# A change to a kernel

A Trainium2 kernel in raw Bass. Each change is traced through the code before it is run; then its result is given, and at the end why.

## The inputs

From the reference program:

~~~python
kernel_name = 'mk_hybrid_d1_jaxref_r8_807b40'
~~~

The reference program's inputs, by name, type and shape:

~~~text
L0_attn_a_x: float32 [2, 2048, 128]
L0_attn_a_w_qkv: float32 [128, 3072]
L0_attn_a_w_conv: float32 [16, 1, 13, 1]
L0_attn_a_w_fc: float32 [1024, 128]
L0_attn_a_b_fc: float32 [128]
L0_attn_b_W_attn: float32 [128, 384]
L0_attn_b_b_attn: float32 [384]
L0_attn_b_W_proj: float32 [128, 128]
L0_attn_b_b_proj: float32 [128]
L0_ffn_w_gate: float32 [352, 128]
L0_ffn_w_up: float32 [352, 128]
L0_ffn_w_down: float32 [128, 352]
~~~

## The kernel

This version passes the check below. Parts that the changes do not touch are left out, as marked.

~~~python
from contextlib import ExitStack
import concourse.bass as bass
from concourse import mybir
F32 = mybir.dt.float32
BF16 = mybir.dt.bfloat16
ALU = mybir.AluOpType
ACT = mybir.ActivationFunctionType
AX = mybir.AxisListType.X
P = 128
B, N = 2, 2048
NT = N // P
TILES = B * NT
H, DH, M = 16, 64, 32
SEG = N // M
HM = H * M
KW = 13
HALO = KW // 2
WO = 114
WI = WO + 2 * HALO
NW = 3
GRP = NW * WO
NG = -(-N // GRP)
NPAD = NG * GRP + 2 * HALO
HG = 4
U = HG * B
CH = H * DH // P
ITERS = 6
WN = NW * NG
LEAD = 2 * ITERS
F = 352
NWT = 6 * P + F
FK = (P, P, F - 2 * P)
BLK = 16
PN = TILES // 2
QN = TILES // 4
FILL = 4
HB, D = 16, 8
QD = 4
# ... lines 39 to 45 left out
FRONT_A, FRONT_B, SCORE_BANK, STATE_BANK, NUM_BANK = 7, 0, 1, 5, 6
ATT_FILL = {13: -4, 19: -3, 25: -2, 31: -1}
# ... lines 48 to 54 stand in the diff
            return ctx.enter_context(nc.sbuf_tensor(name, shape, dt))
        class Signals(dict):
# ... lines 57 to 59 left out
        s = Signals()
        def need(eng, name, value):
# ... lines 62 to 72 stand in the diff
        def part(n):
            used[0] += n
            return arena[:, used[0] - n:used[0]]
        AT = arena[:, :].rearrange("p (g n) -> p g n", g=HG)
        a_bd, aT_bd, wqkvT = (arena[:, k:k + n].rearrange("p (u c) -> p u c", c=P) for k, n in
                              ((NW * GRP, U * P), (NW * GRP + U * P, U * P), (B * NG * GRP, 3 * CH * P)))
        xn_store = sb("XN", [P, TILES * P])
        XN = xn_store[:, :].rearrange("p (t c) -> p t c", c=P)
        xnt = sb("xnt", [P, B * NPAD])
        XNT = xnt[:, :].rearrange("p (b n) -> p b n", b=B)
        xT = [xnt[:, k * QD * P:(k + 1) * QD * P].rearrange("p (k c) -> p k c", k=QD) for k in range(2)]
        hT = [xnt[:, (8 + 6 * k) * P:(14 + 6 * k) * P].rearrange("p (k c n) -> p k c n", k=2, c=3) for k in range(2)]
# ... lines 85 to 90 stand in the diff
        valid = sb("valid", [WI, NG * NW])
        xl = sb("xl", [P, B, M])
        G1_store = sb("G1", [P, B * HM])
# ... lines 94 to 100 stand in the diff
        a2_store = sb("a2", [P, U * M])
        a2 = a2_store[:, :].rearrange("p (u m) -> p u m", m=M)
        a2s = sb("a2s", [P, 5, U])
        small = sb("small", [P, 4])
        row = sb("row", [1, 4])
        ones = sb("ones", [1, P])
        zT_store = sb("zT", [P, U * P])
        zT = zT_store[:, :].rearrange("p (u c) -> p u c", u=U)
        hquant = [t[:, 0:2 * F].rearrange("p (k n) -> p k n", k=2) for t in (band_store, zT_store)]
        kI = sb("kI", [P, 3, P])
        late = sb("late", [P, 3 * U * P])
        y3, y3T, W3 = (late[:, k * U * P:(k + 1) * U * P].rearrange("p (u c) -> p u c", u=U) for k in range(3))
# ... lines 113 to 119 stand in the diff
        xquant = A1[:, 2 * QD * P:3 * QD * P].rearrange("p (k c) -> p k c", k=QD)
        hmoved = [S1[:, k * 2 * F:(k + 1) * 2 * F] for k in range(2)]
        S1v, A1v = (t[0:WI, :].rearrange("p (w n) -> p w n", w=NW) for t in (S1, A1))
        r1 = sb("r1", [WI, 4, NW * H])
        wn, wq = S1[:, 0:NWT], A1[:, 0:NWT]
        kv, prod = late[:, 0:NWT], late[:, NWT:2 * NWT]
        wguT = sb("wguT", [P, 2 * F])
        wdT = sb("wdT", [P, 3, P])
# ... lines 128 to 136 left out
        bias_qk = sb("bias_qk", [P, 4])
        wproj = xn_store[:, 4 * P:5 * P]
        bproj = xn_store[:, 5 * P:6 * P]
        tri = xn_store[:, 6 * P:7 * P]
# ... lines 141 to 147 stand in the diff
        phq, phk, kcum, qn = ([part(QW) for _ in range(2)] for _ in range(4))
# ... lines 149 to 154 left out
        qbd = [t[:, :].rearrange("p (h t) -> p h t", t=QW) for t in (wqkv, qbd1)]
        vbd = [t[:, 0:QD * HB * VW].rearrange("p (k n) -> p k n", k=QD) for t in (early0, early1)]
        ps = ctx.enter_context(nc.psum_tensor("ps", [P, 8, 512], F32))
# ... lines 158 to 163 stand in the diff
            return 3 if w < LEAD - 2 else 4 + w % 2
# ... lines 165 to 174 left out
        def lin_states(n):
            return n - n // NT if n > 0 else 0
        block = ctx.enter_context(nc.Block())
# ... lines 178 to 199 stand in the diff
            sp.dma_start(wattn[:, :], wattn_d).then_inc(s["b_loaded"], 16)
            for k in range(2):
                sp.dma_start(bias_qk[:, k:k + 1], battn_d[k * P:(k + 1) * P].rearrange("(p a) -> p a", a=1)).then_inc(s["b_loaded"], 16)
            sp.dma_start(bias_v[:, :], battn_d[2 * P:3 * P].rearrange("(a n) -> a n", a=1).to_broadcast([P, P])).then_inc(s["b_loaded"], 16)
            sp.dma_start(wproj[:, :], wproj_d).then_inc(s["b_loaded"], 16)
            sp.dma_start(bproj[:, :], bproj_d.rearrange("(a n) -> a n", a=1).to_broadcast([P, P])).then_inc(s["b_loaded"], 16)
            ov = out_d.rearrange("b (t p) c -> p (b t) c", p=P)
            for k in range(QN):
                sp.wait_ge(s["f_x_done"], ffn_pairs(1, 2 * k + 2))
                sp.dma_start(ov[:, QD * k:QD * (k + 1), :], X[:, QD * k:QD * (k + 1), :]).then_inc(s["stored"], 16)
            sp.wait_ge(s["stored"], 16 * QN)
        @block.gpsimd
        def _(g):
            tt = nc.gpsimd.tensor_tensor
            def blocks(t):
                return t.rearrange("p (k j) -> p k j", j=BLK)
            def ffn(p):
                def quantise_x(q):
# ... lines 218 to 220 left out
                    tt(out=xgrid, in0=xmoved, in1=xoff[:, :], op=ALU.subtract).then_inc(s["fx_grid"], 1)
                    g.wait_ge(s["fx_grid"], n + 1)
                    need(g, "fx_T", n)
                    tt(out=blocks(xquant.rearrange("p k c -> p (k c)")), in0=blocks(xgrid),
                       in1=xblk[:, 2, :].unsqueeze(2).broadcast_to([P, QD * P // BLK, BLK]), op=ALU.mult).then_inc(s["fx_quant"], 1)
                def quantise_h(r):
# ... lines 227 to 229 left out
                    tt(out=hgrid, in0=hmoved[k], in1=hoff[k][:, :], op=ALU.subtract).then_inc(s["fh_grid"], 1)
                    g.wait_ge(s["fh_grid"], n + 1)
                    need(g, "fh_T", n - 1)
                    tt(out=blocks(hquant[k].rearrange("p k n -> p (k n)")), in0=blocks(hgrid),
                       in1=hblk[k][:, 2, :].unsqueeze(2).broadcast_to([P, 2 * F // BLK, BLK]), op=ALU.mult).then_inc(s["fh_quant"], 1)
# ... lines 235 to 245 left out
            for b in range(B):
                g.memset(XNT[:, b, 0:HALO], 0.0)
                g.memset(XNT[:, b, HALO + N:NPAD], 0.0)
# ... lines 249 to 256 stand in the diff
            def layernorm_moments(p, q):
                g.wait_ge(s["stats_done"], p * TILES + (q + 1) * QD)
                tiles = slice(q * QD, (q + 1) * QD)
                def const(k):
                    return lnc[:, k:k + 1].broadcast_to([P, QD])
                steps = ((0, mv[:, tiles, 1], const(0), ALU.add), (1, ln[:, 0, tiles], const(1), ALU.pow),
                         (2, mv[:, tiles, 0], const(2), ALU.mult), (3, ln[:, 2, tiles], ln[:, 1, tiles], ALU.mult))
                for k, (o, i0, i1, op) in enumerate(steps):
                    if k in (1, 3):
                        g.wait_ge(s["moment_step"], p * TILES + q * QD + k)
# ... lines 267 to 284 stand in the diff
                g.wait_ge(s["s1_scale"], w + 1)
                need(g, "conv_done", w - NW + 1)
# ... lines 287 to 294 stand in the diff
            def lin_bias(q):
                g.wait_ge(s["lin_xb_done"], q + 1)
                tt(out=X[:, q * QD:(q + 1) * QD, :], in0=X[:, q * QD:(q + 1) * QD, :],
                   in1=bproj[:, :].unsqueeze(1).broadcast_to([P, QD, P]), op=ALU.add).then_inc(s["lin_bias_added"], 1)
# ... lines 299 to 301 left out
            def lin_qk(q):
                g.wait_ge(s["lin_kcum_done"], q + 1)
                need(g, "lin_den_done", q)
                tt(out=qk, in0=phq[q % 2], in1=kcum[q % 2], op=ALU.mult).then_inc(s["lin_qk_done"], 1)
# ... lines 306 to 351 left out
        def _(a):
            act = nc.scalar.activation
# ... lines 354 to 391 stand in the diff
            def att1_copy(w):
                a.wait_ge(s["conv_done"], w + 1)
                act(AT[:, :, w * WO:(w + 1) * WO], ps[:, conv_bank(w), 0:HG * WO].rearrange("p (g n) -> p g n", g=HG),
# ... lines 395 to 400 stand in the diff
                    att1_copy(2 * i - 2)
# ... lines 402 to 413 left out
            def att3_copies(n):
                for k in (1, 3):
                    a.wait_ge(s["p3T_done"], 4 * n + k + 1)
                    act(P3T[:, 4 * k:4 * k + 4, :], banks(5, 1, P), ACT.Copy).then_inc(s["p3T_copied_act"], 1)
            def att3_value(n):
# ... lines 419 to 425 stand in the diff
                    att1_exp(w - 1)
# ... lines 427 to 439 left out
            for k, t in enumerate((y3T, Fv, W3)):
                a.wait_ge(s["w3_done"], k + 1)
                act(t[:, :, :], banks(2 * k, 2, P), ACT.Copy).then_inc(s["w3_copied"], 1)
            def ffn(p):
                def normalise(q):
                    n = ffn_quads(p, q)
                    a.wait_ge(s["moment_step"], (p + p + 1) * TILES + (q + 1) * QD)
                    need(a, "fx_moved", n)
                    for k in range(QD):
                        t = q * QD + k
                        last = act(ps[:, X_BANK, k * P:(k + 1) * P], X[:, t, :], ACT.Identity, scale=rstd[:, t:t + 1],
                                   bias=shift[:, t:t + 1])
# ... lines 452 to 561 left out
            for n in range(TILES):
# ... lines 563 to 577 left out
                if n == 27:
                    a.wait_ge(s["lin_qn_done"], QN)
# ... lines 580 to 585 left out
        def _(v):
            tt, ts, stt = nc.vector.tensor_tensor, nc.vector.tensor_scalar, nc.vector.scalar_tensor_tensor
            reduce, copy, recip = nc.vector.tensor_reduce, nc.vector.tensor_copy, nc.vector.reciprocal
            def tile_stats(p, t):
# ... lines 590 to 611 stand in the diff
            v.wait_ge(s["w_chain"], 2)
            recip(out=blk[:, 1, :], in_=blk[:, 2, :]).then_inc(s["w_chain"], 1)
# ... lines 614 to 668 stand in the diff
                return r1[:, k, w % NW * H:(w % NW + 1) * H]
            def att1_shift(w):
                scores = att1_heads(ps[0:WI, score_bank(w), :])
                v.wait_ge(s["s1_done"], w + 1)
                reduce(out=att1_row(0, w), in_=scores, axis=AX, op=ALU.max).then_inc(s["s1_max"], 1)
# ... lines 674 to 677 left out
            def att1_sum(w):
                v.wait_ge(s["s1_exp"], w + 1)
                reduce(out=att1_row(1, w), in_=att1_heads(S1v[:, w % NW, :]), axis=AX, op=ALU.add).then_inc(s["s1_sum"], 1)
# ... lines 681 to 683 left out
                if edge:
                    v.wait_ge(s["s1_recip"], w // WN * 2 + w % WN // (WN - 1) + 1)
                    ts(out=att1_row(3, w), in0=att1_row(2, w), scalar1=valid[:, w % WN:w % WN + 1], scalar2=None,
                       op0=ALU.mult).then_inc(s["s1_scale"], 1)
            def newton_first(i):
                for hf in range(2):
                    v.wait_ge(s["y_copied"], 2 * i + hf + 1)
                    tt(out=t1[:, 4 * hf:4 * hf + 4, :], in0=kI[:, 0, :].unsqueeze(1).broadcast_to([P, 4, P]),
                       in1=y[:, 4 * hf:4 * hf + 4, :], op=ALU.subtract).then_inc(s["poly0"], 1)
            def newton_poly(i, stage, done):
                for hf in range(2):
                    v.wait_ge(s[done], 2 * i + hf + 1)
                    tt(out=t1[:, 4 * hf:4 * hf + 4, :], in0=kI[:, stage, :].unsqueeze(1).broadcast_to([P, 4, P]),
                       in1=banks(4 + hf, 1, P), op=ALU.subtract).then_inc(s[f"poly{stage}"], 1)
# ... lines 698 to 738 left out
            def ffn(p):
# ... lines 740 to 743 left out
                def scale(name, b, largest, n, free):
# ... lines 745 to 843 left out
            def lin_v(q):
# ... lines 845 to 847 left out
                tt(out=vbd[q % 2].rearrange("p k (h w) -> p k h w", w=VW)[:, :, :, 0:D],
                   in0=ps[:, FRONT_B, :].rearrange("p (k h j) -> p k h j", k=QD, j=D),
                   in1=bias_v[:, :].rearrange("p (h j) -> p h j", j=D).unsqueeze(1).broadcast_to([P, QD, HB, D]),
                   op=ALU.add).then_inc(s["lin_v_copied"], 1)
            def lin_den(q):
                v.wait_ge(s["lin_den_done"], q + 1)
                ts(out=den, in0=ps[:, FRONT_B, 0:QD * HB].rearrange("p (k h) -> p k h", h=HB), scalar1=1e-6, scalar2=None,
                   op0=ALU.add).then_inc(s["lin_den_copied"], 1)
# ... lines 856 to 858 left out
            def lin_qbd(q):
                v.wait_ge(s["lin_rdenT_done"], q + 1)
                need(v, "lin_num_done", (q - 1) * QD)
                tt(out=qn[q % 2], in0=ps[:, FRONT_A, :], in1=phq[q % 2], op=ALU.mult).then_inc(s["lin_qn_done"], 1)
# ... lines 863 to 866 left out
            def lin_mask(n):
                v.wait_ge(s["lin_s01_done"], n + 1)
                need(v, "lin_num_done", n - 1)
                tt(out=masked[n % 2][:, 0:8, :], in0=psf[:, SCORE_BANK * QW:(SCORE_BANK + 2) * QW].rearrange("p (h t) -> p h t", t=P),
                   in1=tri[:, :].unsqueeze(1).broadcast_to([P, 8, P]), op=ALU.mult).then_inc(s["lin_masked_dve"], 1)
            def lin_state(n):
                v.wait_ge(s["lin_state_added"], lin_states(n + 1))
                need(v, "lin_num_done", n)
                tt(out=state[(n + 1) % 2], in0=ps[:, STATE_BANK, 0:P], in1=blockmask[:, :], op=ALU.mult).then_inc(s["lin_state_copied"], 1)
            def lin_out(n):
                v.wait_ge(s["lin_proj_done"], n + 1)
                v.wait_ge(s["lin_bias_added"], n // QD + 1)
                tt(out=X[:, n, :], in0=ps[:, NUM_BANK, 0:P], in1=X[:, n, :], op=ALU.add).then_inc(s["lin_x_done"], 1)
# ... lines 880 to 887 stand in the diff
                    tile_stats(1, n - 1)
# ... lines 889 to 892 left out
            for r in range(PN + 3):
                step0(r)
                if r == 14:
                    v.wait_ge(s["b_loaded"], 16 * 8)
                    v.wait_ge(s["vbd_zeroed"], 2)
                    ts(out=bias_qk[:, 2:4], in0=bias_qk[:, 0:2], scalar1=1.0, scalar2=None, op0=ALU.add).then_inc(s["lin_bias_qk"], 1)
# ... lines 899 to 933 left out
                step1(r)
# ... lines 935 to 997 stand in the diff
                              start=True, stop=True)
                last.then_inc(s[name], 1)
# ... lines 1000 to 1004 left out
            def att1_conv(w):
                pe.wait_ge(s["a1_done"], w + 1)
                need(pe, "conv_copied", w if w < LEAD - 2 else w - 1)
                for g in range(HG):
                    for c in range(4):
                        h = 4 * g + c
                        last = mm(ps[32 * c:32 * c + 32, conv_bank(w), g * WO:(g + 1) * WO], A1v[:, w % NW, h * M:(h + 1) * M],
# ... lines 1012 to 1017 stand in the diff
            def newton_y(i):
                for hf in range(2):
                    pe.wait_ge(s["poly2"], 2 * i + hf + 1)
                    product(0, y, t1, hf, "Y_done")
            def newton_zT(i):
# ... lines 1023 to 1032 stand in the diff
                if i > 0:
                    att1_conv(2 * i - 2)
# ... lines 1035 to 1279 left out
def kernel(**inputs):
# ... lines 1281 to 1284 left out
    qkv = w["L0_attn_a_w_qkv"]
    taps = w["L0_attn_a_w_conv"].reshape(H, KW)
    band = np.zeros((WI, H, WO), taps.dtype)
    for t in range(KW):
        for m in range(WO):
            band[m + t, :, m] = taps[:, t]
    eye = np.eye(P, dtype=np.float32)
    token = np.arange(NG * NW)[None, :] * WO - HALO + np.arange(WI)[:, None]
    blockmask = np.kron(np.eye(HB), np.ones((D, D)))
# ... lines 1294 to 1303 stand in the diff
        "centre": np.eye(WI, WO, -HALO, dtype=np.float32),
        "valid": ((token >= 0) & (token < N)).astype(np.float32),
# ... lines 1306 to 1310 left out
    build(nc, out_d=out, **args)
    r = run_bass_kernel_spmd(nc, [{f"in_{k}": a for k, a in arrays.items()}], core_ids=[0])
    return r.results[0]["out"]
~~~

## The check

Each version is built for the chip and then run in the instruction-level simulator with its race detector on. The run must end, and the outputs must be finite and agree with the reference within bounds. A version can fail by a data race, a semaphore race, a deadlock, NaN or inf, wrong values, a read of memory that it has not written, or a refusal by the build. The simulator fills memory that was never written with NaN and refuses most reads of bytes that still belong to an earlier tile.

## Change 1, to the kernel above

~~~diff
--- before.py
+++ after.py
@@ -48,7 +48,7 @@
 LIN_FILL = {28: -4, 29: -3, 30: -2, 31: -1}
 TIE = 1.0 - 2.0 ** -23
 SQ = (RND / 6.0) ** 0.5
-def build(nc, x_d, wqkv_d, wqkvT_d, band_d, wfc_d, bfc_d, wattn_d, battn_d, wproj_d, bproj_d,
+def build(nc, x_d, wqkvT_d, band_d, wfc_d, bfc_d, wattn_d, battn_d, wproj_d, bproj_d,
           wg_d, wu_d, wd_d, eye_d, scaled_eye_d, tri_d, blockmask_d, headones_d, rowhead_d, valid_d, centre_d, out_d):
     with ExitStack() as ctx:
         def sb(name, shape, dt=F32):
@@ -62,11 +62,13 @@
             if not (isinstance(value, int) and value <= 0):
                 eng.wait_ge(s[name], value)
         X = sb("X", [P, TILES, P])
-        eye = sb("eye", [P, P])
+        eye_store = sb("eye", [P, P + 2])
+        eye = eye_store[:, 0:P]
         stats = sb("stats", [P, TILES, 6])
         mv = sb("mv", [P, TILES, 2])
         ln = sb("ln", [P, 4, TILES])
-        lnc = sb("lnc", [P, 4])
+        lnc = sb("lnc", [P, 5])
+        one = lnc[:, 4:5]
         rstd, shift = ln[:, 1, :], ln[:, 3, :]
         arena = sb("arena", [P, HG * B * NG * GRP])
         used = [0]
@@ -85,6 +87,7 @@
         sil = [xnt[:, 20 * P + k * F:20 * P + (k + 1) * F] for k in range(4)]
         wqkv, qbd1 = sb("wqkv", [P, 2 * H * DH]), sb("qbd1", [P, HR * QW])
         P3, P3T = qbd1[:, :], wqkv[:, :].rearrange("p (t c) -> p t c", c=P)
+        qkM, kqM = (t[:, :].rearrange("p (h c) -> p h c", h=H) for t in (qbd1, wqkv))
         bfc = sb("bfc", [P, P])
         band_store = sb("band", [P, H * WO])
         band = band_store[0:WI, :].rearrange("p (h n) -> p h n", h=H)
@@ -94,7 +97,6 @@
         G1 = G1_store[:, :].rearrange("p (b n) -> p b n", b=B)
         hgrid = G1_store[:, 0:2 * F]
         early0, early1 = sb("early0", [P, 3 * CH * P]), sb("early1", [P, 3 * CH * P])
-        qbd_in, kbd_in = (early0[:, k * CH * P:(k + 1) * CH * P].rearrange("p (c b m) -> p c b m", c=CH, b=B) for k in range(2))
         wfc = early0[:, 2 * CH * P:].rearrange("p (c n) -> p c n", c=CH)
         Mh = early1[:, 0:H * P].rearrange("p (h n) -> p h n", h=H)
         G3 = early1[:, H * P:].rearrange("p (b n) -> p b n", b=B)
@@ -113,7 +115,7 @@
         centre = late[0:WI, 2 * NWT:2 * NWT + WO]
         m3 = sb("m3", [P, 3, B])
         Fv = y3
-        z, y, t1 = y3, y3T, W3
+        y, t1 = y3T, W3
         S1 = sb("S1", [P, NW * HM])
         A1 = sb("A1", [P, NW * HM])
         xmoved, xgrid = (A1[:, k * QD * P:(k + 1) * QD * P] for k in range(2))
@@ -141,7 +143,6 @@
         blockmask = xn_store[:, 7 * P:8 * P]
         headones = sb("headones", [P, HB])
         rowhead = sb("rowhead", [P, HR])
-        one = sb("one", [P, 1])
         used[0] = 0
         xb = part(QW).rearrange("p (k c) -> p k c", c=P)
         xbT, eq, ek, qk = (part(QW) for _ in range(4))
@@ -158,6 +159,10 @@
         psf = ps[:, :, :].rearrange("p a b -> p (a b)")
         def banks(k, n, width):
             return psf[:, k * 512:(k + n) * 512].rearrange("p (u n) -> p u n", n=width)
+        def quad_banks(q):
+            return banks(2 * (q % 2), 2, 2 * P)
+        def pair_bank(g):
+            return 4 + g % 4
         def score_bank(w):
             return 2 if w < LEAD else 7
         def conv_bank(w):
@@ -178,22 +183,36 @@
         @block.sync
         def _(sp):
             xv = x_d.rearrange("b (t p) c -> p (b t) c", p=P)
-            for q in range(TILES // QD):
+            def load_x(q):
                 sp.dma_start(X[:, q * QD:(q + 1) * QD, :], xv[:, q * QD:(q + 1) * QD, :]).then_inc(s[f"x_loaded{q}"], 16)
+            def load_qk(half):
+                for k in range(2):
+                    c = k * CH + half * CH // 2
+                    sp.dma_start(wqkvT[:, c:c + CH // 2, :],
+                                 wqkvT_d[c * P:(c + CH // 2) * P, :].rearrange("(c p) n -> p c n", p=P)).then_inc(s[f"qk_loaded{half}"], 16)
+            load_x(0)
+            sp.dma_start(eye_store[:, :], eye_d).then_inc(s["eye_loaded"], 16)
+            load_x(1)
+            load_x(2)
+            load_qk(0)
+            load_x(3)
+            load_x(4)
+            load_qk(1)
+            for q in range(5, QN):
+                load_x(q)
             sp.wait_ge(s["wn_zeroed"], 1)
             for j, w in enumerate((wg_d, wu_d)):
                 sp.dma_start(wn[:, 3 * j * P:(3 * j + 2) * P].rearrange("p (c n) -> p c n", n=P),
                              w[0:2 * P, :].rearrange("(c p) n -> p c n", p=P)).then_inc(s["ffn_loaded"], 16)
                 sp.dma_start(wn[0:FK[2], (3 * j + 2) * P:(3 * j + 3) * P], w[2 * P:F, :]).then_inc(s["ffn_loaded"], 16)
             sp.dma_start(wn[:, 6 * P:NWT], wd_d).then_inc(s["ffn_loaded"], 16)
-            for t, d in ((eye, eye_d), (kI, scaled_eye_d), (valid, valid_d), (headones, headones_d), (rowhead, rowhead_d),
-                         (centre, centre_d)):
+            sp.dma_start(band[:, :, :], band_d).then_inc(s["band_loaded"], 16)
+            sp.dma_start(centre, centre_d).then_inc(s["band_loaded"], 16)
+            sp.dma_start(wqkvT[:, 2 * CH:, :], wqkvT_d[2 * CH * P:, :].rearrange("(c p) n -> p c n", p=P)).then_inc(s["a_loaded"], 16)
+            sp.dma_start(wfc[:, :, :], wfc_d.rearrange("(c p) n -> p c n", p=P)).then_inc(s["a_loaded"], 16)
+            for t, d in ((kI, scaled_eye_d), (valid, valid_d), (headones, headones_d), (rowhead, rowhead_d)):
                 sp.dma_start(t[tuple(slice(None) for _ in t.shape)], d).then_inc(s["consts_loaded"], 16)
-            sp.dma_start(wqkv[:, :], wqkv_d[:, 0:2 * H * DH]).then_inc(s["a_loaded"], 16)
-            sp.dma_start(wqkvT, wqkvT_d.rearrange("(c p) n -> p c n", p=P)).then_inc(s["a_loaded"], 16)
-            sp.dma_start(wfc[:, :, :], wfc_d.rearrange("(c p) n -> p c n", p=P)).then_inc(s["a_loaded"], 16)
-            sp.dma_start(bfc[:, :], bfc_d.rearrange("(a n) -> a n", a=1).to_broadcast([P, P])).then_inc(s["a_loaded"], 16)
-            sp.dma_start(band[:, :, :], band_d).then_inc(s["a_loaded"], 16)
+            sp.dma_start(bfc[:, :], bfc_d.rearrange("(a n) -> a n", a=1).to_broadcast([P, P])).then_inc(s["bfc_loaded"], 16)
             sp.wait_ge(s["av_done"], U)
             for t, d in ((tri, tri_d), (blockmask, blockmask_d)):
                 sp.dma_start(t, d).then_inc(s["b_loaded"], 16)
@@ -249,8 +268,6 @@
             for k, c in enumerate((1e-5, -0.5, -1.0, RND * 4.0 / 3.0)):
                 g.memset(lnc[:, k:k + 1], c)
             g.memset(ones[:, :], 1.0)
-            g.memset(qbd_in, 0.0)
-            g.memset(kbd_in, 0.0)
             g.memset(a_bd, 0.0)
             g.memset(one[:, :], 1.0).then_inc(s["filled"], 1)
             g.wait_ge(s["filled"], 1)
@@ -267,18 +284,14 @@
                     tt(out=ln[:, o, tiles], in0=i0, in1=i1, op=op).then_inc(s["moment_step"], 1)
             for q in range(TILES // QD):
                 layernorm_moments(0, q)
+            g.wait_ge(s["band_loaded"], 16 * 2)
+            tt(out=band[:, :, :], in0=band[:, :, :], in1=centre[:, :].unsqueeze(1).broadcast_to([WI, H, WO]),
+               op=ALU.add).then_inc(s["band_done"], 1)
             g.wait_ge(s["w_chain"], 6)
             tt(out=wn, in0=prod, in1=offset[:, :], op=ALU.subtract).then_inc(s["w_grid"], 1)
             g.wait_ge(s["w_grid"], 1)
             tt(out=blocks(wq), in0=blocks(wn), in1=blk[:, 2, :].unsqueeze(2).broadcast_to([P, NWT // BLK, BLK]),
                op=ALU.mult).then_inc(s["w_quant"], 1)
-            g.wait_ge(s["a_loaded"], 16 * 5)
-            g.wait_ge(s["consts_loaded"], 16 * 6)
-            tt(out=band[:, :, :], in0=band[:, :, :], in1=centre[:, :].unsqueeze(1).broadcast_to([WI, H, WO]),
-               op=ALU.add).then_inc(s["band_done"], 1)
-            g.wait_ge(s["xn_done"], TILES)
-            tt(out=X[:, :, :], in0=X[:, :, :], in1=bfc[:, :].unsqueeze(1).broadcast_to([P, TILES, P]),
-               op=ALU.add).then_inc(s["bfc_added"], 1)
             g.wait_ge(s["mh_done"], 2)
             g.memset(vbd[0], 0.0).then_inc(s["vbd_zeroed"], 1)
             def att1_scale(w):
@@ -287,8 +300,15 @@
                 tt(out=A1v[:, w % NW, :].rearrange("p (h m) -> p h m", m=M), in0=S1v[:, w % NW, :].rearrange("p (h m) -> p h m", m=M),
                    in1=r1[:, 3, w % NW * H:(w % NW + 1) * H].unsqueeze(2).broadcast_to([WI, H, M]),
                    op=ALU.mult).then_inc(s["a1_done"], 1)
+            def bfc_add(q):
+                tt(out=X[:, q * QD:(q + 1) * QD, :], in0=X[:, q * QD:(q + 1) * QD, :],
+                   in1=bfc[:, :].unsqueeze(1).broadcast_to([P, QD, P]), op=ALU.add).then_inc(s["bfc_added"], 1)
+            g.wait_ge(s["wT_done"], 1)
+            g.wait_ge(s["bfc_loaded"], 16)
             for w in range(B * WN):
                 att1_scale(w)
+                if w >= LEAD and w % NW == 0:
+                    bfc_add((w - LEAD) // NW)
             g.wait_ge(s["w3_done"], 2)
             g.memset(vbd[1], 0.0).then_inc(s["vbd_zeroed"], 1)
             (step0, finish0), (step1, _) = ffn(0), ffn(1)
@@ -354,38 +374,60 @@
             def held(name, value):
                 a.wait_ge(s[name], value)
                 a.nop(nofuse=True)
-            for k in range(TILES // 4):
-                a.wait_ge(s["xnT_done"], 4 * k + 4)
-                b, t = divmod(4 * k, NT)
-                act(XNT[:, b, HALO + t * P:HALO + (t + 4) * P], ps[:, k % 2, :], ACT.Copy).then_inc(s["xnT_copied"], 1)
+            def normalise_tiles(q):
+                a.wait_ge(s["moment_step"], (q + 1) * QD)
+                for t in range(q * QD, q * QD + 3):
+                    last = act(XN[:, t, :], X[:, t, :], ACT.Identity, scale=rstd[:, t:t + 1], bias=shift[:, t:t + 1])
+                last.then_inc(s["xn_act"], 1)
+            def xnT_copy(q):
+                b, t = divmod(q * QD, NT)
+                a.wait_ge(s["xnT_done"], q + 1)
+                if q == QN - 1:
+                    a.wait_ge(s["xl_copied"], QN)
+                act(XNT[:, b, HALO + t * P:HALO + (t + QD) * P].rearrange("p (k c) -> p k c", c=P), quad_banks(q)[:, :, 0:P],
+                    ACT.Copy).then_inc(s["xnT_copied"], 1)
+            def product_copy(t, g):
+                a.wait_ge(s["pairs_done"], g + 1)
+                act(t[:, g % 4 * 4:g % 4 * 4 + 4, :], banks(pair_bank(g), 1, P), ACT.Copy).then_inc(s["pairs_copied_act"], 1)
+            def g_copy(t, k, bank):
+                a.wait_ge(s["g_done"], k + 1)
+                act(t[:, :, k % 2 * HM // 2:(k % 2 + 1) * HM // 2].rearrange("p b (h m) -> p b h m", m=M),
+                    ps[:, bank, :].rearrange("p (h b m) -> p b h m", b=B, m=M), ACT.Copy,
+                    scale=DH ** -0.5 / SEG).then_inc(s["g_copied"], 1)
+            for q in range(QN):
+                normalise_tiles(q)
+                if q > 0:
+                    xnT_copy(q - 1)
+                if q in (5, 7):
+                    product_copy(kqM, q - 4)
+            xnT_copy(QN - 1)
+            product_copy(qkM, 5)
             a.wait_ge(s["w_chain"], 4)
             act(offset[:, 0:NWT], kv[:, 0:NWT], ACT.Abs, scale=RND).then_inc(s["w_abs"], 1)
-            a.wait_ge(s["wT_done"], 1)
-            act(wguT[:, :].rearrange("p (g n) -> p g n", g=2), ps[:, 2:4, 0:F], ACT.Copy)
-            act(wdT[:, 0:2, :], ps[:, 4, 0:2 * P].rearrange("p (c n) -> p c n", n=P), ACT.Copy)
-            act(wdT[0:FK[2], 2, :], ps[0:FK[2], 4, 2 * P:3 * P], ACT.Copy).then_inc(s["wT_copied"], 1)
-            a.wait_ge(s["filled"], 1)
-            for k, (t, c) in enumerate(((qbd_in, DH ** -0.5 / SEG), (kbd_in, 1.0 / SEG))):
-                a.wait_ge(s["landmarks_done"], k + 1)
-                act(t[0:DH, :, :, 0:M], ps[0:DH, 5 + k, :].rearrange("p (c b m) -> p c b m", b=B, m=M), ACT.Copy, scale=c)
-                act(t[DH:P, :, :, M:2 * M], ps[DH:P, 5 + k, :].rearrange("p (c b m) -> p c b m", b=B, m=M),
-                    ACT.Copy, scale=c).then_inc(s["landmarks_copied"], 1)
-            for k, (t, c) in enumerate(((G1, DH ** -0.5), (G3, 1.0))):
-                a.wait_ge(s["g_done"], k + 1)
-                for b in range(B):
-                    last = act(t[:, b, :].rearrange("p (c m) -> p c m", m=2 * M),
-                               banks(2 * k, 2, P)[:, :, 2 * M * b:2 * M * (b + 1)], ACT.Copy, scale=c)
-                last.then_inc(s["g_copied"], 1)
-            for k in range(2):
+            g_copy(G1, 0, 0)
+            g_copy(G1, 1, 1)
+            product_copy(qkM, 7)
+            a.wait_ge(s["a2_shifted"], 1)
+            act(a2[:, :, :], a2[:, :, :], ACT.Exp, scale=1.0 / SEG).then_inc(s["a2_exp"], 1)
+            g_copy(G3, 2, 3)
+            a.wait_ge(s["aT_done"], 1)
+            act(aT_bd[:, 0:4, :], banks(0, 1, P), ACT.Copy).then_inc(s["aT_copied"], 1)
+            a.wait_ge(s["aT_summed"], 1)
+            act(aT_bd[:, 4:8, :], banks(1, 1, P), ACT.Copy).then_inc(s["aT_copied"], 1)
+            g_copy(G3, 3, 4)
+            def weights_copy():
+                a.wait_ge(s["wT_done"], 1)
+                act(wguT[:, :].rearrange("p (g n) -> p g n", g=2), ps[:, 5:7, 0:F], ACT.Copy)
+                act(wdT[:, 0:2, :], ps[:, 7, 0:2 * P].rearrange("p (c n) -> p c n", n=P), ACT.Copy)
+                act(wdT[0:FK[2], 2, :], ps[0:FK[2], 7, 2 * P:3 * P], ACT.Copy).then_inc(s["wT_copied"], 1)
+            def mh_copy(k):
                 a.wait_ge(s["mh_done"], k + 1)
-                act(Mh[:, CH * k:CH * (k + 1), :], banks(4 + 2 * k, 2, P), ACT.Copy).then_inc(s["mh_copied"], 1)
-            a.wait_ge(s["a2_shifted"], 1)
-            act(a2[:, :, :], a2[:, :, :], ACT.Exp).then_inc(s["a2_exp"], 1)
-            a.wait_ge(s["aT_done"], 1)
-            act(aT_bd, banks(4, 2, P), ACT.Copy).then_inc(s["aT_copied"], 1)
+                act(Mh[:, CH * k:CH * (k + 1), :], banks(3 * k + 3, 2, P), ACT.Copy).then_inc(s["mh_copied"], 1)
             def newton_y(i, hf):
                 a.wait_ge(s["Y_done"], 2 * i + hf + 1)
-                act(y[:, 4 * hf:4 * hf + 4, :], banks(hf, 1, P), ACT.Copy, scale=0.25 if i else 1.0).then_inc(s["y_copied"], 1)
+                if i == 0:
+                    a.wait_ge(s["norm_copied"], 1)
+                act(y[:, 4 * hf:4 * hf + 4, :], banks(hf, 1, P), ACT.Copy, scale=0.25 if i else small[:, 2:3]).then_inc(s["y_copied"], 1)
             def att1_exp(w):
                 a.wait_ge(s["s1_shifted"], w + 1)
                 act(S1v[:, w % NW, :], S1v[:, w % NW, :], ACT.Exp).then_inc(s["s1_exp"], 1)
@@ -395,6 +437,9 @@
                     ACT.Copy).then_inc(s["conv_copied"], 1)
             for hf in range(2):
                 newton_y(0, hf)
+            weights_copy()
+            mh_copy(0)
+            mh_copy(1)
             for i in range(ITERS):
                 att1_exp(2 * i)
                 if i > 0:
@@ -419,7 +464,7 @@
                 a.wait_ge(s["av_done"], n + 1)
                 a.wait_ge(s["s3_recip"], n + 1)
                 act(y3[:, n, :], ps[:, 6, 0:P], ACT.Copy, scale=m3[:, 2, n % B:n % B + 1]).then_inc(s["y3_done"], 1)
-            a.wait_ge(s["g_copied"], 2)
+            a.wait_ge(s["g_copied"], 4)
             for n in range(U):
                 w = LEAD + NW * n
                 if n > 0:
@@ -590,22 +635,38 @@
                 nc.vector.bn_stats(out=stats[:, t, :], in_=X[:, t, :]).then_inc(s["stats_raw"], 1)
                 v.wait_ge(s["stats_raw"], p * TILES + t + 1)
                 nc.vector.bn_aggr(out=mv[:, t, :], in_=stats[:, t, :]).then_inc(s["stats_done"], 1)
-            def normalise_quad(q):
+            def normalise_tile(q):
                 v.wait_ge(s["moment_step"], (q + 1) * QD)
-                for t in range(q * QD, (q + 1) * QD):
-                    ts(out=XN[:, t, :], in0=X[:, t, :], scalar1=rstd[:, t:t + 1], scalar2=shift[:, t:t + 1],
-                       op0=ALU.mult, op1=ALU.add).then_inc(s["xn_done"], 1)
-            for q in range(TILES // QD):
+                t = q * QD + 3
+                ts(out=XN[:, t, :], in0=X[:, t, :], scalar1=rstd[:, t:t + 1], scalar2=shift[:, t:t + 1],
+                   op0=ALU.mult, op1=ALU.add).then_inc(s["xn_dve"], 1)
+            def xl_copy(q):
+                b, k = divmod(q, QN // B)
+                v.wait_ge(s["xnT_done"], q + 1)
+                if q < QN - 1:
+                    v.wait_ge(s["xnT_copied"], q + 1)
+                copy(out=xl[:, b, 8 * k:8 * k + 8].rearrange("p (t k) -> p t k", k=2),
+                     in_=quad_banks(q)[:, :, P:P + 2]).then_inc(s["xl_copied"], 1)
+            def product_copy(t, g):
+                v.wait_ge(s["pairs_done"], g + 1)
+                copy(out=t[:, g % 4 * 4:g % 4 * 4 + 4, :], in_=banks(pair_bank(g), 1, P)).then_inc(s["pairs_copied_dve"], 1)
+            for q in range(QN):
                 v.wait_ge(s[f"x_loaded{q}"], 16)
                 for t in range(q * QD, (q + 1) * QD):
                     tile_stats(0, t)
                 if q > 0:
-                    normalise_quad(q - 1)
-            normalise_quad(TILES // QD - 1)
+                    normalise_tile(q - 1)
+                if q > 1:
+                    xl_copy(q - 2)
+                if q in (4, 6):
+                    product_copy(kqM, q - 4)
+            normalise_tile(QN - 1)
+            xl_copy(QN - 2)
             v.wait_ge(s["ffn_loaded"], 16 * 5)
             def by_block(t):
                 return t.rearrange("p (k j) -> p k j", j=BLK)
             reduce(out=blk[:, 0, :], in_=by_block(wn), axis=AX, op=ALU.max, apply_absolute_value=True).then_inc(s["w_chain"], 1)
+            xl_copy(QN - 1)
             v.wait_ge(s["w_chain"], 1)
             ts(out=blk[:, 2, :], in0=blk[:, 0, :], scalar1=1.0 / 6.0, scalar2=1e-12, op0=ALU.mult,
                op1=ALU.max).then_inc(s["w_chain"], 1)
@@ -614,55 +675,51 @@
             v.wait_ge(s["w_chain"], 3)
             stt(out=by_block(kv), in0=by_block(wn), scalar=TIE, in1=blk[:, 1, :].unsqueeze(2).broadcast_to([P, NWT // BLK, BLK]),
                 op0=ALU.mult, op1=ALU.mult).then_inc(s["w_chain"], 1)
+            product_copy(qkM, 4)
             v.wait_ge(s["w_abs"], 1)
             ts(out=offset[:, :], in0=offset[:, :], scalar1=RND_MIN, scalar2=None, op0=ALU.max).then_inc(s["w_chain"], 1)
             v.wait_ge(s["w_chain"], 5)
             tt(out=prod, in0=kv, in1=offset[:, :], op=ALU.add).then_inc(s["w_chain"], 1)
-            for b in range(B):
-                v.wait_ge(s["xnT_copied"], NT // 4 * (b + 1))
-                reduce(out=xl[:, b, :], in_=XNT[:, b, HALO:HALO + N].rearrange("p (m l) -> p m l", l=SEG),
-                       axis=AX, op=ALU.add).then_inc(s["landmark_sums"], 1)
+            product_copy(qkM, 6)
+            scores2 = banks(2, 1, M)[:, 0:U, :]
             v.wait_ge(s["sim2_done"], 1)
-            for c in range(4):
-                last = copy(out=a2[32 * c:32 * c + 32, :, :],
-                            in_=ps[32 * c:32 * c + 32, c % 2, 0:U * M].rearrange("p (u m) -> p u m", m=M))
-            last.then_inc(s["sim2_copied"], 1)
-            v.wait_ge(s["sim2_copied"], 1)
-            reduce(out=a2s[:, 0, :], in_=a2[:, :, :], axis=AX, op=ALU.max).then_inc(s["a2_chain"], 1)
+            reduce(out=a2s[:, 0, :], in_=scores2, axis=AX, op=ALU.max).then_inc(s["a2_chain"], 1)
             v.wait_ge(s["a2_chain"], 1)
-            tt(out=a2[:, :, :], in0=a2[:, :, :], in1=a2s[:, 0, :].unsqueeze(2).broadcast_to([P, U, M]),
+            v.wait_ge(s["w_quant"], 1)
+            tt(out=a2[:, :, :], in0=scores2, in1=a2s[:, 0, :].unsqueeze(2).broadcast_to([P, U, M]),
                op=ALU.subtract).then_inc(s["a2_shifted"], 1)
             v.wait_ge(s["a2_exp"], 1)
             reduce(out=a2s[:, 1, :], in_=a2[:, :, :], axis=AX, op=ALU.add).then_inc(s["a2_chain"], 1)
             v.wait_ge(s["a2_chain"], 2)
             recip(out=a2s[:, 2, :], in_=a2s[:, 1, :]).then_inc(s["a2_chain"], 1)
             v.wait_ge(s["a2_chain"], 3)
-            tt(out=a2[:, :, :], in0=a2[:, :, :], in1=a2s[:, 2, :].unsqueeze(2).broadcast_to([P, U, M]),
-               op=ALU.mult).then_inc(s["a2_chain"], 1)
-            v.wait_ge(s["a2_chain"], 4)
             v.wait_ge(s["filled"], 1)
             for c in range(4):
-                last = copy(out=a_bd[32 * c:32 * c + 32, :, 32 * c:32 * c + 32], in_=a2[32 * c:32 * c + 32, :, :])
+                k = slice(32 * c, 32 * c + 32)
+                last = tt(out=a_bd[k, :, 32 * c:32 * c + 32], in0=a2[k, :, :], in1=a2s[k, 2, :].unsqueeze(2).broadcast_to([32, U, M]),
+                          op=ALU.mult)
             last.then_inc(s["abd_done"], 1)
-            reduce(out=a2s[:, 3, :], in_=a2[:, :, :], axis=AX, op=ALU.add).then_inc(s["a2_chain"], 1)
-            v.wait_ge(s["a2_chain"], 5)
+            tt(out=a2s[:, 3, :], in0=a2s[:, 1, :], in1=a2s[:, 2, :], op=ALU.mult).then_inc(s["a2_chain"], 1)
+            v.wait_ge(s["a2_chain"], 4)
             reduce(out=small[:, 0:1], in_=a2s[:, 3, :], axis=AX, op=ALU.max).then_inc(s["a2_chain"], 1)
+            v.wait_ge(s["aT_done"], 1)
+            reduce(out=a2s[:, 4, 4:8], in_=banks(1, 1, P), axis=AX, op=ALU.add).then_inc(s["aT_summed"], 1)
             v.wait_ge(s["aT_copied"], 1)
-            reduce(out=a2s[:, 4, :], in_=aT_bd, axis=AX, op=ALU.add).then_inc(s["a2_chain"], 1)
-            v.wait_ge(s["a2_chain"], 7)
+            reduce(out=a2s[:, 4, 0:4], in_=banks(0, 1, P), axis=AX, op=ALU.add).then_inc(s["aT_summed"], 1)
+            v.wait_ge(s["aT_summed"], 2)
             reduce(out=small[:, 1:2], in_=a2s[:, 4, :], axis=AX, op=ALU.max).then_inc(s["sums_done"], 1)
             v.wait_ge(s["sums_rows_done"], 1)
-            reduce(out=row[:, 0:2], in_=ps[0:1, 6, 0:2 * P].rearrange("p (k n) -> p k n", n=P), axis=AX,
+            reduce(out=row[:, 0:2], in_=ps[0:1, 2, 0:2 * P].rearrange("p (k n) -> p k n", n=P), axis=AX,
                    op=ALU.max).then_inc(s["a2_chain"], 1)
-            v.wait_ge(s["a2_chain"], 8)
+            v.wait_ge(s["a2_chain"], 6)
             tt(out=row[:, 2:3], in0=row[:, 0:1], in1=row[:, 1:2], op=ALU.mult).then_inc(s["a2_chain"], 1)
-            v.wait_ge(s["a2_chain"], 9)
+            v.wait_ge(s["a2_chain"], 7)
             recip(out=row[:, 3:4], in_=row[:, 2:3]).then_inc(s["norm_done"], 1)
             v.wait_ge(s["norm_spread"], 1)
-            copy(out=small[:, 2:3], in_=ps[:, 7, 0:1]).then_inc(s["a2_chain"], 1)
-            v.wait_ge(s["a2_chain"], 10)
-            ts(out=z, in0=aT_bd, scalar1=small[:, 2:3], scalar2=None, op0=ALU.mult)
+            copy(out=small[:, 2:3], in_=ps[:, 2, 2 * P:2 * P + 1]).then_inc(s["norm_copied"], 1)
+            v.wait_ge(s["norm_copied"], 1)
             ts(out=zT[:, :, :], in0=a_bd, scalar1=small[:, 2:3], scalar2=None, op0=ALU.mult).then_inc(s["z0_done"], 1)
+            v.wait_ge(s["consts_loaded"], 16 * 4)
             def att1_heads(t):
                 return t.rearrange("p (h m) -> p h m", m=M)
             def att1_row(k, w):
@@ -880,8 +937,8 @@
             def lin_stats(n):
                 v.wait_ge(s["lin_x_done"], n + 1)
                 tile_stats(3, n)
-            v.wait_ge(s["bfc_added"], 1)
             for n in range(TILES):
+                v.wait_ge(s["bfc_added"], n // QD + 1)
                 att_out(n)
                 if n > 0:
                     v.wait_ge(s["att_x_done"], n)
@@ -935,63 +992,64 @@
         @block.tensor
         def _(pe):
             mm, tp = nc.tensor.matmul, nc.tensor.transpose
-            pe.wait_ge(s["consts_loaded"], 16 * 6)
-            for t in range(TILES):
-                pe.wait_ge(s["xn_done"], t + 1)
-                k = t // 4
-                if t % 4 == 0:
-                    need(pe, "xnT_copied", k - 1)
-                tp(ps[:, k % 2, (t % 4) * P:(t % 4 + 1) * P], XN[:, t, :], eye[:, :]).then_inc(s["xnT_done"], 1)
-            pe.wait_ge(s["w_quant"], 1)
-            for g in range(2):
-                for c in range(3):
-                    tp(ps[:, 2 + g, c * P:c * P + FK[c]], wq[0:FK[c], (3 * g + c) * P:(3 * g + c + 1) * P],
-                       eye[0:FK[c], 0:FK[c]])
-            for c in range(3):
-                last = tp(ps[0:FK[c], 4, c * P:(c + 1) * P], wq[:, 6 * P + c * P:6 * P + c * P + FK[c]], eye[:, :])
-            last.then_inc(s["wT_done"], 1)
-            pe.wait_ge(s["a_loaded"], 16 * 5)
-            pe.wait_ge(s["landmark_sums"], B)
-            for k in range(2):
-                for c in range(CH):
-                    last = mm(ps[:, 5 + k, c * B * M:(c + 1) * B * M], wqkv[:, (k * CH + c) * P:(k * CH + c + 1) * P],
-                              xl[:, :, :].rearrange("p b m -> p (b m)"), start=True, stop=True)
-                last.then_inc(s["landmarks_done"], 1)
-            pe.wait_ge(s["landmarks_copied"], 2)
-            pe.wait_ge(s["xnT_copied"], TILES // 4)
-            for r in range(2):
-                for u in range(U):
-                    for c in (r, r + 2):
-                        ch, b = 2 * (u // B) + c // 2, u % B
-                        last = mm(ps[32 * c:32 * c + 32, r, u * M:(u + 1) * M],
-                                  qbd_in[DH * r:DH * r + DH, ch, b, M * r:M * r + M],
-                                  kbd_in[DH * r:DH * r + DH, ch, b, M * r:M * r + M], start=True, stop=True)
+            pe.wait_ge(s["eye_loaded"], 16)
+            def quad_transposes(q):
+                need(pe, "xnT_copied", q - 1)
+                need(pe, "xl_copied", q - 1)
+                pe.wait_ge(s["xn_act"], q + 1)
+                for k in range(QD):
+                    if k == 3:
+                        pe.wait_ge(s["xn_dve"], q + 1)
+                    last = mm(quad_banks(q)[:, k, 0:P + 2], XN[:, q * QD + k, :], eye_store[:, :], start=True, stop=True)
+                last.then_inc(s["xnT_done"], 1)
+            def pair_products(k, g):
+                need(pe, "pairs_copied_act", 2 * k)
+                need(pe, "pairs_copied_dve", 2 * k)
+                for h in range(4 * g, 4 * g + 4):
+                    r, c = DH * (h % 2), h // 2
+                    last = mm(banks(pair_bank(g), 1, P)[:, h % 4, :], wqkvT[r:r + DH, (1 - k) * CH + c, :], wqkvT[r:r + DH, k * CH + c, :],
+                              start=True, stop=True)
+                last.then_inc(s["pairs_done"], 1)
+            def landmark_products(t, bank, half):
+                for h in range(H // 2 * half, H // 2 * half + H // 2):
+                    last = mm(banks(bank, 1, B * M)[:, h % (H // 2), :], t[:, h, :], xl[:, :, :].rearrange("p b m -> p (b m)"),
+                              start=True, stop=True)
+                last.then_inc(s["g_done"], 1)
+            for q in range(QN):
+                quad_transposes(q)
+                if 3 <= q < 7:
+                    if q % 2:
+                        pe.wait_ge(s[f"qk_loaded{q // 5}"], 32)
+                    pair_products(0, q - 3)
+            pair_products(1, 0)
+            pe.wait_ge(s["xnT_copied"], QN - 1)
+            pe.wait_ge(s["xl_copied"], QN)
+            landmark_products(kqM, 0, 0)
+            landmark_products(kqM, 1, 1)
+            pair_products(1, 1)
+            pair_products(1, 2)
+            pe.wait_ge(s["xnT_copied"], QN)
+            pe.wait_ge(s["g_copied"], 2)
+            for b in range(B):
+                for c in range(4):
+                    last = mm(banks(2, 1, M)[32 * c:32 * c + 32, 0:U, :].rearrange("p (g b) m -> p g b m", b=B)[:, :, b, :], xl[:, b, :],
+                              G1[:, b, :].rearrange("p (g c m) -> p g c m", c=4, m=M)[:, :, c, :], start=True, stop=True)
             last.then_inc(s["sim2_done"], 1)
-            pe.wait_ge(s["sim2_copied"], 1)
-            pe.wait_ge(s["wT_copied"], 1)
-            for k, t in enumerate((kbd_in, qbd_in)):
-                for c in range(CH):
-                    last = mm(banks(2 * k, 2, P)[:, c, :], wqkvT[:, k * CH + c, :],
-                              t[:, c, :, :].rearrange("p b m -> p (b m)"), start=True, stop=True)
-                last.then_inc(s["g_done"], 1)
-            for k in range(2):
-                for c in range(CH):
-                    last = mm(banks(4 + 2 * k, 2, P)[:, c, :], wqkvT[DH * k:DH * (k + 1), 2 * CH + c, :],
-                              wfc[DH * k:DH * (k + 1), c, :], start=True, stop=True)
-                last.then_inc(s["mh_done"], 1)
+            pair_products(1, 3)
+            pe.wait_ge(s["pairs_copied_dve"], 3)
+            pe.wait_ge(s["pairs_copied_act"], 3)
+            landmark_products(qkM, 3, 0)
             pe.wait_ge(s["abd_done"], 1)
-            pe.wait_ge(s["mh_copied"], 2)
             for u in range(U):
-                last = tp(banks(4, 2, P)[:, u, :], a_bd[:, u, :], eye[:, :])
+                last = tp(banks(0, 2, P)[:, u, :], a_bd[:, u, :], eye[:, :])
             last.then_inc(s["aT_done"], 1)
+            pe.wait_ge(s["pairs_copied_dve"], 4)
+            pe.wait_ge(s["pairs_copied_act"], 4)
+            landmark_products(qkM, 4, 1)
             pe.wait_ge(s["sums_done"], 1)
             for k in range(2):
-                last = mm(ps[0:1, 6, k * P:(k + 1) * P], small[:, k:k + 1], eye[:, :], start=True, stop=True)
+                last = mm(ps[0:1, 2, k * P:(k + 1) * P], small[:, k:k + 1], eye[:, :], start=True, stop=True)
             last.then_inc(s["sums_rows_done"], 1)
-            pe.wait_ge(s["norm_done"], 1)
-            mm(ps[:, 7, 0:1], ones[:, :], row[:, 3:4], start=True, stop=True).then_inc(s["norm_spread"], 1)
-            pe.wait_ge(s["z0_done"], 1)
-            pe.wait_ge(s["g_copied"], 2)
             def product(bank, lhsT, rhs, hf, name):
                 for u in range(4):
                     last = mm(banks(bank + hf, 1, P)[:, u, :], lhsT[:, 4 * hf + u, :], rhs[:, 4 * hf + u, :],
@@ -1012,6 +1070,8 @@
                                   band[:, h, :], start=True, stop=True)
                 last.then_inc(s["conv_done"], 1)
             def newton_mid(i, stage, name):
+                if i == 0 and stage == 0:
+                    pe.wait_ge(s["mh_copied"], 1)
                 for hf in range(2):
                     pe.wait_ge(s[f"poly{stage}"], 2 * i + hf + 1)
                     product(4, y, t1, hf, name)
@@ -1023,10 +1083,33 @@
                 for hf in range(2):
                     pe.wait_ge(s["poly2"], 2 * i + hf + 1)
                     need(pe, "zT_copied", 2 * i - 1 + hf)
+                    if i == 0:
+                        pe.wait_ge(s["z0_done"], 1)
+                        pe.wait_ge(s["mh_copied"], 2)
                     product(6, t1, zT, hf, "zT_done")
+            pe.wait_ge(s["aT_copied"], 2)
             for hf in range(2):
-                product(0, aT_bd, z, hf, "Y_done")
+                product(0, aT_bd, aT_bd, hf, "Y_done")
+            pe.wait_ge(s["norm_done"], 1)
+            mm(ps[:, 2, 2 * P:2 * P + 1], ones[:, :], row[:, 3:4], start=True, stop=True).then_inc(s["norm_spread"], 1)
+            pe.wait_ge(s["w_quant"], 1)
+            for g in range(2):
+                for c in range(3):
+                    tp(ps[:, 5 + g, c * P:c * P + FK[c]], wq[0:FK[c], (3 * g + c) * P:(3 * g + c + 1) * P],
+                       eye[0:FK[c], 0:FK[c]])
+            for c in range(3):
+                last = tp(ps[0:FK[c], 7, c * P:(c + 1) * P], wq[:, 6 * P + c * P:6 * P + c * P + FK[c]], eye[:, :])
+            last.then_inc(s["wT_done"], 1)
+            pe.wait_ge(s["a_loaded"], 16 * 2)
+            pe.wait_ge(s["g_copied"], 4)
+            for k in range(2):
+                need(pe, "wT_copied", k)
+                for c in range(CH):
+                    last = mm(banks(3 * k + 3, 2, P)[:, c, :], wqkvT[DH * k:DH * (k + 1), 2 * CH + c, :],
+                              wfc[DH * k:DH * (k + 1), c, :], start=True, stop=True)
+                last.then_inc(s["mh_done"], 1)
             pe.wait_ge(s["band_done"], 1)
+            pe.wait_ge(s["norm_copied"], 1)
             for i in range(ITERS):
                 att1_scores(2 * i)
                 newton_mid(i, 0, "U_done")
@@ -1294,10 +1377,11 @@
     headones = np.kron(np.eye(HB), np.ones((D, 1)))
     rowhead = np.tile(np.kron(np.eye(HR), np.ones((D, 1))), (RG, 1))
     arrays = {
-        "x": w["L0_attn_a_x"], "wqkv": qkv, "wqkvT": np.ascontiguousarray(qkv.T), "band": band,
+        "x": w["L0_attn_a_x"], "wqkvT": np.ascontiguousarray(qkv.T), "band": band,
         "wfc": w["L0_attn_a_w_fc"], "bfc": w["L0_attn_a_b_fc"], "wattn": w["L0_attn_b_W_attn"],
         "battn": w["L0_attn_b_b_attn"], "wproj": w["L0_attn_b_W_proj"], "bproj": w["L0_attn_b_b_proj"],
-        "wg": w["L0_ffn_w_gate"], "wu": w["L0_ffn_w_up"], "wd": w["L0_ffn_w_down"], "eye": eye,
+        "wg": w["L0_ffn_w_gate"], "wu": w["L0_ffn_w_up"], "wd": w["L0_ffn_w_down"],
+        "eye": np.concatenate([eye, np.kron(np.eye(2, dtype=np.float32), np.ones((SEG, 1), np.float32))], axis=1),
         "scaled_eye": np.stack([7 * eye, 15 * eye, 13 * eye], axis=1),
         "tri": np.triu(np.ones((P, P), np.float32)), "blockmask": blockmask.astype(np.float32),
         "headones": headones.astype(np.float32), "rowhead": rowhead.astype(np.float32),
~~~

### Trace

1. Hunks in order.
 - Build signature: drops `wqkv_d`.
 - `eye_store` [P, P+2], with `eye` a view of it; `one` becomes column 4 of `lnc`.
 - `qkM`, `kqM` alias `qbd1`, `wqkv`. `qbd_in`, `kbd_in`, `z` go.
 - `quad_banks` (banks 0-3) and `pair_bank` (banks 4-7).
 - sync: new DMA order; semaphores `eye_loaded`, `qk_loaded{0,1}`, `band_loaded`, `bfc_loaded`; `a_loaded` now 2 DMAs, `consts_loaded` 4.
 - gpsimd: band add moved ahead of the weight grid; `bfc_add` per quad inside the scale loop.
 - scalar: three of four normalisations, transposed copies, product, G, aT, weight and Mh copies.
 - vector: the fourth normalisation, `xl_copy`, product copies, a2 chain, norm.
 - tensor: transposes by plain matmul, pair products, landmark products, sim2, aT, sums, Newton start, wT, mh.
 - Host: `eye` gains two segment-sum columns.

2. Quad transposes. `quad_banks(q)` is 1024 fp32 split into four of 256, so each 130-wide output stays in one bank. Quad 0 uses banks 0-1, quad 1 banks 2-3, quad 7 banks 2-3. `XN.T @ eye_store` gives the transpose plus two sums of 64 tokens. `xl[:, b, 8*k:8*k+8]` with k = 0..3 fills 32 columns per batch. Quad q reuses the banks of q-2 after `need(pe, "xnT_copied", q - 1)` and the same for `xl_copied`: both count quads 0..q-2.

3. Do ACT and DVE read one bank together? For q < 7 `xl_copy` waits `xnT_copied` q+1. For q = 7 the order is reversed by `a.wait_ge(s["xl_copied"], QN)`. No overlap.

4. Can that pipeline cycle? Trip 0: DVE stats 0, gpsimd moments, ACT three tiles. DVE normalises tile 3 in trip 1. Trip 4: PE quad 3 needs `xn_dve` 4, issued in DVE trip 4 before `product_copy(kqM, 0)`, and `xl_copied` 2, from trip 3. Trip 7: ACT `product_copy(kqM, 3)` needs the pair after quad 6, which needs `xl_copied` 5 from DVE trip 6. The tail `xl_copy(7)` needs quad 7, whose `xn_dve` 8 and `xl_copied` 6 are earlier on DVE. No cycle.

5. Pair products, loads. q=3 waits `qk_loaded0` at 32 and q=5 waits `qk_loaded1` at 32, each the total of two DMAs. Heads 0-7 use chunks 0-3 (half 0), heads 8-15 chunks 4-7 (half 1). These bytes arrive in time.

6. Pair products, counts. DVE takes groups 0,2,4,6 and ACT 1,3,5,7, on separate semaphores. The second round's `need(..., 2 * k)` is 2 on both, so banks 4-7 and all of `kqM` are copied. Landmark products of `qkM` heads 0-7 wait 3 and 3 (groups 4, 5), the rest 4 and 4. Counts agree.

7. Pair products, the array. `r, c = DH * (h % 2), h // 2` and the operands are `wqkvT[r:r + DH, ...]`, K = 64. For group 0 the matmuls are h=0 on partitions 0-63, h=1 on 64-127, h=2 on 0-63, h=3 on 64-127. All four write `banks(pair_bank(g), 1, P)`, bank 4, all 128 partitions, at columns 0, 128, 256, 384. Is that two row tiles in one bank? Yes: operand start partition 64 sets the row tile. The Trainium skill's page on PSUM states that different row tiles may not access one PSUM bank at the same time, that ordering them is left to software, and that disjoint columns still collide with wide outputs.

8. Does anything separate h=0 from h=1? Between them there is no wait; only `last.then_inc(s["pairs_done"], 1)` follows h=3. The TensorE page states that such tiles run concurrently, with starts about 4 ns apart. It also says matmuls complete in program order, but that leaves the two streams overlapping while they write. Columns being disjoint keeps values apart, yet not the bank accesses. Group 1 (h=4..7) in bank 5, and the second round, repeat it: eight groups in all.

9. How does the earlier code treat the same shape? The removed sim2 put row half r into bank `r`. The Mh products still give `DH * k` its own banks, `banks(3 * k + 3, 2, P)` = 3-4 and 6-7, with a `need` on `wT_copied` between. There, neighbouring matmuls of different row halves never share a bank; the new function is the one place that mixes them. Whether the detector models row tiles is not shown, which leaves some doubt.

10. Landmark products, G. `kqM.T @ xl` is Wq·Wk^T applied to key landmark sums; the scale `DH ** -0.5 / SEG` is right for G1, and symmetrically for G3. Banks 0, 1 were freed by `xnT_copied` 7 and `xl_copied` 8; bank 3 by `xnT_copied` 8; bank 4 by `pairs_copied_dve` 3. These are K = 128 matmuls, one row tile.

11. sim2. Index u = g*B+b with partition block c is head 4g+c, as the removed `ch` formula gave. K is 128 with column tiles 32c, same row tile, bank 2. Exp carries the remaining `1.0 / SEG`. The DVE `tt` has one PSUM input.

12. a2 chain counts: max 1, sum 2, recip 3, row sum 4, `small` 5, `row` 6, product 7. Waits 1, 2, 3, 4, 6, 7 match. aT: DVE sums bank 1 while ACT copies bank 0, then they swap under `aT_summed` 1 and `aT_copied` 1. No collision.

13. Norm and Newton start. Banks 0-1 are rewritten after `aT_copied` 2 and, through `sums_done`, both sums. ACT scales by `small[:, 2:3]` after `norm_copied`. Bank 2 is free for scores after PE's own wait on `norm_copied`.

14. wT in banks 5-7 follows 4 and 4 product copies. Mh in 3-4 follows `g_copied` 4; in 6-7 follows `wT_copied` 1. `newton_mid` waits `mh_copied` 1 and `newton_zT` waits 2. ACT copies weights, then Mh, matching PE's order.

15. Aliases. `y` and `t1` in `late` overlap `kv`, `prod`, `centre`; the DVE wait on `w_quant`, which follows the band add on gpsimd, precedes both. A1 is rewritten after `g.wait_ge(s["wT_done"], 1)`.

16. `bfc_add` runs at w = 12, 15, ..., 33, eight quads; `att_out(n)` waits `n // QD + 1`, at most 8. Host columns and DMA counts (5, 2, 2, 4, 1) match the printed waits.

17. Weighing: synchronisation counts, liveness and arithmetic close on the printed lines. One fault stands: `pair_products` streams adjacent matmuls from row halves 0 and 64 into one PSUM bank with nothing between them, first at bank 4 after quad 3. If it is caught, it is as a PSUM bank conflict. The forecast is that failure, with a real chance that the detector takes TensorE queue order as enough.

Verdict before the run: it fails with a data race (chance of passing: 45 in 100).

### Result

The version failed with a data race.

~~~text
PsumBankConflict: PSUM bank conflict (core 0): PE WRITE(ps) and the earlier PE WRITE(ps) both use PSUM bank 4, partitions 0-31, and nothing orders them: the earlier instruction is PE instruction #17 and engine PE is only synchronized with PE instructions through #8. PSUM collision: two Tensor Engine matmuls from different row tiles (stationary operands at SBUF partitions 0 and 64, tiling mode 64x128) write the same PSUM bank quadrant (partitions 0-127 and 0-127) without ordering. The PE array runs different row tiles of one tiling mode concurrently; on trn2 this is NRT error 1004 (PSUM_COLLISION) at 4 or more fp32 columns per matmul and silently wrong sums at 1-2 columns.
Prior Instruction I-4733 :  PE Matmult wait:S[qk_loaded0]>=32 out=[dt.float32@ps_set+2048:[[4096, 128], [1, 128]]] in=[dt.float32@arena_set+4104:[[16416, 64], [1, 128]], dt.float32@arena_set+5128:[[16416, 64], [1, 128]]] start_tensor_calc=True stop_tensor_calc=True tile_size=(64, 128) tile_position=(0, 0) 
Current Instruction I-4734 :  PE Matmult out=[dt.float32@ps_set+2176:[[4096, 128], [1, 128]]] in=[dt.float32@arena_set+1054728:[[16416, 64], [1, 128]], dt.float32@arena_set+1055752:[[16416, 64], [1, 128]]] start_tensor_calc=True stop_tensor_calc=True tile_size=(64, 128) tile_position=(64, 0) 
~~~

## Trying a fix

Steps 7 and 8 found it: PE writes I-4733 and I-4734 are h=0 and h=1 of group 0, stationary partitions 0 and 64, both in bank 4. Each bank needs one row half; since `landmark_products` indexes by head, it must follow the regrouping, which covers both rounds.

~~~diff
--- before.py
+++ after.py
@@ -1006,12 +1006,13 @@
                 need(pe, "pairs_copied_act", 2 * k)
                 need(pe, "pairs_copied_dve", 2 * k)
-                for h in range(4 * g, 4 * g + 4):
-                    r, c = DH * (h % 2), h // 2
-                    last = mm(banks(pair_bank(g), 1, P)[:, h % 4, :], wqkvT[r:r + DH, (1 - k) * CH + c, :], wqkvT[r:r + DH, k * CH + c, :],
+                for j in range(4):
+                    r, c = DH * (g % 2), 4 * (g // 2) + j
+                    last = mm(banks(pair_bank(g), 1, P)[:, j, :], wqkvT[r:r + DH, (1 - k) * CH + c, :], wqkvT[r:r + DH, k * CH + c, :],
                               start=True, stop=True)
                 last.then_inc(s["pairs_done"], 1)
             def landmark_products(t, bank, half):
                 for h in range(H // 2 * half, H // 2 * half + H // 2):
-                    last = mm(banks(bank, 1, B * M)[:, h % (H // 2), :], t[:, h, :], xl[:, :, :].rearrange("p b m -> p (b m)"),
+                    slot = h // 8 * 8 + h % 2 * 4 + h % 8 // 2
+                    last = mm(banks(bank, 1, B * M)[:, h % (H // 2), :], t[:, slot, :], xl[:, :, :].rearrange("p b m -> p (b m)"),
                               start=True, stop=True)
                 last.then_inc(s["g_done"], 1)
~~~

Group g now takes one parity of four chunks, so banks 4 and 6 see only row half 0, banks 5 and 7 only row half 64, in both rounds. Groups 0 and 1 still need only chunks 0-3, so loads and copy counts stand. The new risk is the slot mapping: head 1 goes to slot 4 and head 8 to slot 8, within the same copied halves. Later phases, which the early stop hid, remain the larger doubt. Chance of passing: 82 in 100.

The patched version passed the check.

The run confirms the regrouping and the slot mapping together; the patched version was not run on a chip. The patch cures the fault without an added wait. It gives up the alternation of row halves inside a group, so the two halves can meet only at a group boundary. The forecast's "banks 4 and 6 see only row half 0" holds for the pair products: the later k = 1 Mh products write bank 6 from row half 64, after the `wT_copied` wait.

## Why change 1 failed

The rule is in the message and in the Trainium skill's page on PSUM: different row tiles of one tiling mode may not access one bank quadrant at the same time, and software must order them. Before the change `pair_products` did not exist, and the removed sim2 code kept each row half in its own bank.

A chip would be harmed: message and page both give error 1004 at 4 or more columns, and these matmuls write 128.

The trace in hindsight. Steps 7 and 8 decided it and hold. The recounts hold too: eight groups, `a2_chain` ending at 7, eight `bfc_add` calls at w = 12 to 33, and DMA counts 5, 2, 2, 4 and 1. Step 9's doubt, whether the detector models row tiles, is settled: it does, and queue order does not satisfy it. Much of what steps 4 and 10 to 14 cover lies past the first failure; the patched version leaves those waits and counts as they were and passes.

To carry over. When a change issues matmuls from different row tiles, such as K = 64 products whose operands start at partitions 0 and 64, list the output bank and quadrants of each. Two row tiles of one tiling mode that write one bank quadrant must be ordered, by a wait or an explicit drain between them, or kept apart, for instance in separate banks, even with disjoint columns and whether or not the two matmuls are neighbours.
